# A change to a kernel

A Trainium2 kernel in Tile. Each change is traced through the code before it is run; then its result is given, and at the end why.

## The inputs

From the reference program:

~~~python
kernel_name = 'mk_xattn_ffn_d4_seqx_r8_e49e8a'
~~~

The reference program's inputs, by name, type and shape:

~~~text
x: float32 [8, 128, 128]
ctx_1024: float32 [8, 77, 128]
mask_Bx1xSxS2_if1: int32 [8, 1, 128, 77]
L0_xattn_w_q: float32 [128, 128]
L0_xattn_b_q: float32 [128]
L0_xattn_w_k: float32 [128, 128]
L0_xattn_b_k: float32 [128]
L0_xattn_w_v: float32 [128, 128]
L0_xattn_b_v: float32 [128]
L0_xattn_w_o: float32 [128, 128]
L0_xattn_b_o: float32 [128]
L0_ffn_gamma_x: float32 [128]
L0_ffn_gamma_slot: float32 [128]
L0_ffn_slot_embeds: float32 [8, 64, 128]
L0_ffn_w1: float32 [128, 512]
L0_ffn_w2: float32 [512, 128]
L1_xattn_ln_gamma: float32 [128]
L1_xattn_ln_beta: float32 [128]
L1_xattn_w_q: float32 [128, 1024]
L1_xattn_w_kv: float32 [128, 2048]
L1_xattn_w_out: float32 [1024, 128]
L1_xattn_b_out: float32 [128]
L1_xattn_gate: float32 [1]
L1_ffn_gate_w: float32 [128, 64]
L1_ffn_gate_b: float32 [64]
L1_ffn_w1: float32 [64, 128, 512]
L1_ffn_b1: float32 [64, 512]
L1_ffn_w2: float32 [64, 512, 128]
L1_ffn_b2: float32 [64, 128]
L2_xattn_Wq: float32 [128, 128]
L2_xattn_bq: float32 [128]
L2_xattn_Wk: float32 [128, 128]
L2_xattn_bk: float32 [128]
L2_xattn_Wv: float32 [128, 128]
L2_xattn_bv: float32 [128]
L2_xattn_Wo: float32 [128, 128]
L2_xattn_bo: float32 [128]
L2_xattn_g1: float32 [128]
L2_xattn_b1: float32 [128]
L2_xattn_W1: float32 [128, 512]
L2_xattn_bf1: float32 [512]
L2_xattn_W2: float32 [512, 128]
L2_xattn_bf2: float32 [128]
L2_xattn_g2: float32 [128]
L2_xattn_b2: float32 [128]
L2_ffn_Wqkv: float32 [6, 128, 3072]
L2_ffn_q_scale: float32 [6, 64]
L2_ffn_k_scale: float32 [6, 64]
L2_ffn_Wo: float32 [6, 1024, 128]
L2_ffn_ln_g: float32 [6, 128]
L2_ffn_ln_b: float32 [6, 128]
L2_ffn_W1: float32 [6, 128, 682]
L2_ffn_b1: float32 [6, 682]
L2_ffn_W2: float32 [6, 341, 128]
L2_ffn_b2: float32 [6, 128]
L3_xattn_ln_scale: float32 [128]
L3_xattn_ln_bias: float32 [128]
L3_xattn_Wq: float32 [128, 512]
L3_xattn_Wkv: float32 [128, 1024]
L3_xattn_Wo: float32 [512, 128]
L3_ffn_wqkv: float32 [2, 128, 1536]
L3_ffn_q_scale: float32 [2, 64]
L3_ffn_k_scale: float32 [2, 64]
L3_ffn_wo: float32 [2, 512, 128]
L3_ffn_ln_g: float32 [2, 128]
L3_ffn_ln_b: float32 [2, 128]
L3_ffn_w1: float32 [2, 128, 682]
L3_ffn_b1: float32 [2, 682]
L3_ffn_w2: float32 [2, 341, 128]
L3_ffn_b2: float32 [2, 128]
~~~

## The kernel

This version passes the check below. Parts that the changes do not touch are left out, as marked.

~~~python
# ... lines 1 to 4 stand in the diff
from concourse import mybir
from concourse.masks import make_identity
from concourse._compat import with_exitstack
F32 = mybir.dt.float32
BF16 = mybir.dt.bfloat16
I32 = mybir.dt.int32
U32 = mybir.dt.uint32
AF = mybir.ActivationFunctionType
ALU = mybir.AluOpType
AX = mybir.AxisListType
PSUM = bass.MemoryType.PSUM
DRAM = bass.MemoryType.DRAM
P = 128
B = 8
# ... lines 19 to 25 stand in the diff
        self.at, self.parts, self.n = {}, [], 0
    def add(self, name, a):
        a = np.asarray(a)
        a = a.reshape(a.shape[0], -1)
        self.at[name] = (self.n, a.shape[1])
        self.n += a.shape[1]
        self.parts.append(a)
    def array(self):
        return np.ascontiguousarray(np.concatenate(self.parts, axis=1))
def chunked(w):
    return w.reshape(-1, P, w.shape[-1]).transpose(1, 0, 2).reshape(P, -1)
def padded_rows(w, rows):
    out = np.zeros((rows,) + w.shape[1:], w.dtype)
    out[: w.shape[0]] = w
    return out
def gated_bias(b):
    return padded_rows_halves(b).reshape(6, P).T
def padded_rows_halves(b):
# ... lines 44 to 50 stand in the diff
    t = np.arange(P, dtype=np.float32)
    fr = t[:, None] * inv[None, :]
    fr = np.concatenate([fr, fr], -1)
    base = (half + np.float32(0.4 * 64)) / np.float32(1.4 * 64)
    power = (t - P // 2) / np.float32(window // 2)
    sc = base[None, :] ** power[:, None]
    sc = np.concatenate([sc, sc], -1)
    sign = np.where(np.arange(64) < 32, -1.0, 1.0).astype(np.float32)
    cos, sin = np.cos(fr), np.sin(fr) * sign
    return np.stack([8 * cos * sc, 8 * sin * sc, cos / sc, sin / sc], 1).astype(np.float32)
def shape_constants():
    c = Pack()
    p = np.arange(P)
    f = np.float32
    c.add("tri", (p[:, None] < p[None, :]).astype(f))
    c.add("shift", (p[:, None] == p[None, :] - 1).astype(f))
# ... lines 67 to 72 stand in the diff
    c.add("heads", (p[:, None] // 8 == np.arange(16)[None, :]).astype(f))
    inv = np.float32(1.0) / np.float32(10000.0) ** (np.arange(0, 8, 2, dtype=f) / np.float32(8))
    fr = np.repeat(p[:, None].astype(f) * inv[None, :], 2, axis=1)
    cos, sin = np.cos(fr), np.sin(fr) * np.tile(np.array([-1.0, 1.0], f), 4)
    s = f(1.0 / np.sqrt(8.0))
    c.add("rope", np.stack([cos * s, sin * s, cos, sin], 1).astype(f))
    c.add("xpos32", rotary_constants(32))
    c.add("xpos64", rotary_constants(64))
    return c
def laid_out(i):
    i = {k: np.asarray(v) for k, v in i.items()}
    cst = shape_constants()
    row = Pack()
# ... lines 86 to 92 stand in the diff
                 "L1_xattn_ln_gamma", "L1_xattn_ln_beta", "L3_xattn_ln_scale", "L3_xattn_ln_bias"):
        col.add(name, i[name].reshape(P, 1))
    col.add("L2_xattn_bf1", i["L2_xattn_bf1"].reshape(4, P).T)
    for m in ("L2_ffn", "L3_ffn"):
        col.add(m + "_ln_g", i[m + "_ln_g"].T)
        col.add(m + "_ln_b", i[m + "_ln_b"].T)
        col.add(m + "_b1", np.concatenate([gated_bias(b) for b in i[m + "_b1"]], 1))
    col.add("L1_ffn_b1", i["L1_ffn_b1"].reshape(NE, 4, P).transpose(2, 0, 1))
# ... lines 101 to 103 left out
    w0.add("L0_slots", chunked(i["L0_ffn_slot_embeds"].reshape(512, P)))
    w0.add("L0_w1", i["L0_ffn_w1"])
    w0.add("L0_w2", chunked(i["L0_ffn_w2"]))
    w1 = Pack()
    w1.add("L1_q", i["L1_xattn_w_q"])
    w1.add("L1_kv", i["L1_xattn_w_kv"])
    w1.add("L1_o", chunked(i["L1_xattn_w_out"]))
    w = Pack()
    w.add("L1_gate", i["L1_ffn_gate_w"])
    for name in ("Wq", "Wk", "Wv", "Wo", "W1"):
        w.add("L2_" + name, i["L2_xattn_" + name])
    w.add("L2_W2", chunked(i["L2_xattn_W2"]))
    w.add("L3_q", i["L3_xattn_Wq"])
# ... lines 117 to 124 stand in the diff
    experts = np.concatenate(
        [i["L1_ffn_w1"], i["L1_ffn_w2"].reshape(NE, 4, P, P).transpose(0, 2, 1, 3).reshape(NE, P, 512)], 2)
    arrays = {
        "x": i["x"], "mask": i["mask_Bx1xSxS2_if1"].reshape(B, P, KC),
        "ctxT": np.ascontiguousarray(i["ctx_1024"].reshape(B * KC, P).T),
        "cst": cst.array(), "row": row.array(), "col": col.array(), "w0": w0.array(), "w1": w1.array(),
        "w": w.array(),
        "experts": np.ascontiguousarray(experts), "expert_b2": i["L1_ffn_b2"],
        "l2a": l2a, "l2b": l2b, "l3a": l3a, "l3b": l3b,
    }
    return arrays, {"cst": cst.at, "row": row.at, "col": col.at, "w0": w0.at, "w1": w1.at, "w": w.at}
class Chip:
    def __init__(self, ctx, tc, a, at, early):
        self.tc, self.nc, self.a, self.at = tc, tc.nc, a, at
# ... lines 139 to 145 stand in the diff
        for h in range(2):
            nc.sync.dma_start(self.x[:, 4 * h : 4 * h + 4, :],
                              a["x"][4 * h : 4 * h + 4].rearrange("b s d -> s b d"))
        self.pack("col", self.keep)
        self.pack("w0", early)
        self.ctxT = self.keep.tile([P, B * KC], F32, name="ctxT_sb")
        nc.sync.dma_start(self.ctxT, a["ctxT"])
        self.pack("row", self.keep)
        self.pack("cst", self.keep)
        self.pack("w1", early)
        self.pack("w", self.keep)
        self.ident = self.keep.tile([P, P], F32, name="ident")
        make_identity(nc, self.ident)
        self.identb = self.keep.tile([P, P], BF16, name="identb")
        nc.vector.tensor_copy(self.identb, self.ident)
        self.ones = self.keep.tile([P, P], F32, name="ones")
        nc.gpsimd.memset(self.ones, 1.0)
        self.mhalf = self.keep.tile([P, 32], F32, name="mhalf")
        nc.gpsimd.memset(self.mhalf, -0.5)
    def pack(self, name, pool):
        src = self.a[name]
        t = pool.tile([P, src.shape[1]], F32, name="p_" + name)
        self.nc.sync.dma_start(t, src if src.shape[0] == P else src.to_broadcast([P, src.shape[1]]))
        self.packs[name] = t
# ... lines 170 to 177 stand in the diff
        self.turn ^= 1
        if self.turn:
            self.nc.vector.tensor_copy(out, in_)
        else:
            self.nc.scalar.copy(out, in_)
    def inv_root(self, out, v, n, least=None):
        nc = self.nc
        t = self.tiny.tile([P, n], F32, tag="var", name="var")
        if least is None:
            nc.gpsimd.tensor_scalar(t, v, EPS, None, ALU.add)
        else:
            nc.gpsimd.tensor_scalar(t, v, least, None, ALU.max)
        nc.gpsimd.tensor_tensor(out, t, self.mhalf[:, :n], ALU.pow)
    def normed(self, outs, ins):
        nc, n = self.nc, len(ins)
        mv = self.tiny.tile([P, n, 2], F32, tag="mv", name="mv")
        rstd = self.tiny.tile([P, n], F32, tag="rstd", name="rstd")
        for j, v in enumerate(ins):
            st = self.tiny.tile([P, 6], F32, tag="st", name="st")
            nc.vector.bn_stats(st, v)
            nc.vector.bn_aggr(mv[:, j, :], st)
        self.inv_root(rstd, mv[:, :, 1], n)
        for j, v in enumerate(ins):
            nc.vector.tensor_scalar(outs[j], v, mv[:, j, 0:1], rstd[:, j : j + 1], ALU.subtract, ALU.mult)
    def turned(self, ins, parts=P):
# ... lines 203 to 206 left out
    def x_half(self, h):
        return [self.x[:, 4 * h + j, :] for j in range(4)]
def spread(ap, n, at):
    ap = ap.unsqueeze(at)
    shape = list(ap.shape)
    shape[at] = n
    return ap.to_broadcast(shape)
def attend(c, pool, sc, nk, v, nh, av, by_head):
    nc = c.nc
    nm = c.tiny.tile([P, nh], F32, tag="nm", name="nm")
    nc.vector.tensor_reduce(nm, sc, AX.X, ALU.max, negate=True)
    pr = pool.tile([P, nh, nk], F32, tag="pr", name="pr", bufs=3)
# ... lines 219 to 224 left out
    tp = c.turned([pr[:, j, :] for j in range(nh)], nk)
# ... lines 226 to 239 left out
def attention_by_8(c, pool, b, qT, kT, v9, wo, bo, mask=None):
    nc = c.nc
    kb = pool.tile([P, 16, KC], F32, tag="kb", name="kb", bufs=2)
    nc.gpsimd.tensor_tensor(kb, spread(kT, 16, 1), spread(c.get("cst", "heads"), KC, 2), ALU.mult)
    av = c.bank("av", [P, 16, 9])
    for g in range(4):
        sc = c.bank("sc", [P, 4, KC])
        nc.tensor.matmul(sc, lhsT=qT, rhs=kb[:, 4 * g : 4 * g + 4, :], start=True, stop=True)
        src = sc
        if mask is not None:
            kept, fill = mask
# ... lines 251 to 256 left out
    oT = pool.tile([P, P], F32, tag="oT8", name="oT8", bufs=2)
# ... lines 258 to 266 left out
        ps = c.mm([KC, 4, P])
# ... lines 268 to 275 left out
def l0_xattn(c):
    nc, tc = c.nc, c.tc
    with tc.tile_pool(name="s_l0x", bufs=2, reuse_waits="tile") as pool, tc.tile_pool(
        name="s_l0x1", bufs=1, reuse_waits="tile"
    ) as once:
        mi = once.tile([P, B, KC], I32, name="mi")
        nc.sync.dma_start(mi, c.a["mask"].rearrange("b s k -> s b k"))
        mf = once.tile([P, B, KC], F32, name="mf")
        nc.vector.tensor_copy(mf, mi)
        fill = once.tile([P, B, KC], F32, name="fill")
        nc.vector.tensor_scalar(fill, mf, 0.0, -1e9, ALU.is_equal, ALU.mult)
        kept = once.tile([P, B, KC], F32, name="kept")
        nc.vector.tensor_scalar(kept, mf, 0.0, None, ALU.not_equal)
        kT = once.tile([P, B, KC], F32, name="kT")
        for h in range(2):
            ps = c.mm([P, 4 * KC])
            nc.tensor.matmul(ps, lhsT=c.get("w0", "L0_w_k"), rhs=c.ctxT[:, h * 4 * KC : (h + 1) * 4 * KC],
                             start=True, stop=True)
            nc.vector.tensor_scalar(kT[:, 4 * h : 4 * h + 4, :].rearrange("p b k -> p (b k)"), ps,
                                    c.get("col", "L0_xattn_b_k"), None, ALU.add)
        v9 = context_values_9(c, once, c.get("w0", "L0_w_v"), c.get("row", "L0_xattn_b_v"))
        for h in range(2):
            xh = pool.tile([P, 4, P], F32, name="xh")
            c.normed([xh[:, j, :] for j in range(4)], c.x_half(h))
            xT = pool.tile([P, 4, P], F32, name="xT")
            c.copy(xT, c.turned([xh[:, j, :] for j in range(4)]))
            ps = c.mm([P, 4 * P])
            nc.tensor.matmul(ps, lhsT=c.get("w0", "L0_w_q"), rhs=xT.rearrange("p b s -> p (b s)"),
                             start=True, stop=True)
            qT = pool.tile([P, 4 * P], F32, name="qT")
            nc.vector.tensor_scalar(qT, ps, c.get("col", "L0_xattn_b_q"), float(1.0 / np.sqrt(8.0)), ALU.add, ALU.mult)
            for j in range(4):
                b = 4 * h + j
                out = attention_by_8(c, pool, b, qT[:, j * P : (j + 1) * P], kT[:, b, :], v9[:, b],
                                     c.get("w0", "L0_w_o"), c.get("row", "L0_xattn_b_o"),
                                     (kept[:, b, :], fill[:, b, :]))
                nc.vector.tensor_tensor(c.x[:, b, :], c.x[:, b, :], out, ALU.add)
def row_scales(c, pool, src, n):
    nc = c.nc
    sq = pool.tile([P, n, P], F32, tag="rms_sq", name="rms_sq")
    nc.gpsimd.tensor_tensor(sq, src, src, ALU.mult)
    ss = c.tiny.tile([P, n], F32, tag="ss", name="ss")
# ... lines 318 to 322 left out
def l0_ffn(c):
    nc, tc = c.nc, c.tc
    with tc.tile_pool(name="s_l0f", bufs=2, reuse_waits="tile") as pool, tc.tile_pool(
        name="s_l0f1", bufs=1, reuse_waits="tile"
    ) as once:
        se = c.get("w0", "L0_slots").rearrange("p (c d) -> p c d", d=P)
        r = row_scales(c, pool, se, 4)
        sn = once.tile([P, 4, P], F32, name="sn")
# ... lines 331 to 339 left out
            xh = pool.tile([P, 4, P], F32, name="xh")
# ... lines 341 to 375 left out
        w2 = c.get("w0", "L0_w2").rearrange("p (c d) -> p c d", d=P)
        for b in range(B):
            hT = pool.tile([P, 4, 512], F32, tag="hT", name="hT")
# ... lines 379 to 393 left out
def attention_by_64(c, pool, b, qT, kb, v, nch, nk, wo, bias=None, mask=None, by_head=False):
# ... lines 395 to 397 left out
        sc = c.bank("sc", [P, 4, nk])
# ... lines 399 to 404 left out
        av = c.bank("av", [P, 4, 65])
        attend(c, pool, sc, nk, lambda j: v[:, 4 * g + j, :], 4, av, by_head)
        divided(c, o[:, 4 * g : 4 * g + 4, :], av, 4, 64)
    of = o.rearrange("p h d -> p (h d)")
    oT = pool.tile([P, nch, P], F32, tag="oT64", name="oT64", bufs=2)
# ... lines 410 to 417 left out
def xattn_64(c, name, nch, wq, wkv, wo, gamma, beta, bias, finish):
    nc, tc = c.nc, c.tc
    inner = nch * P
    with tc.tile_pool(name=name, bufs=2, reuse_waits="tile") as pool, tc.tile_pool(
        name=name + "1", bufs=1, reuse_waits="tile"
# ... lines 423 to 441 left out
            xh = pool.tile([P, 4, P], F32, name="xh")
# ... lines 443 to 447 left out
            qT = pool.tile([P, nch, 4 * P], F32, name="qT", bufs=1)
# ... lines 449 to 458 left out
def l1_xattn(c):
    nc = c.nc
    tg = c.keep.tile([P, 1], F32, name="tg")
    nc.scalar.activation(tg, c.get("row", "L1_xattn_gate"), AF.Tanh)
    def finish(b, out):
        nc.vector.scalar_tensor_tensor(c.x[:, b, :], out, tg, c.x[:, b, :], ALU.mult, ALU.add)
    xattn_64(c, "s_l1x", 8, c.get("w1", "L1_q"), c.get("w1", "L1_kv"), c.get("w1", "L1_o").rearrange("p (c d) -> p c d", d=P),
             c.get("col", "L1_xattn_ln_gamma"), c.get("col", "L1_xattn_ln_beta"),
             c.get("row", "L1_xattn_b_out"), finish)
def l3_xattn(c):
    nc = c.nc
    def finish(b, out):
        nc.vector.tensor_tensor(c.x[:, b, :], c.x[:, b, :], out, ALU.add)
    xattn_64(c, "s_l3x", 4, c.get("w", "L3_q"), c.get("w", "L3_kv"),
             c.get("w", "L3_o").rearrange("p (c d) -> p c d", d=P),
             c.get("col", "L3_xattn_ln_scale"), c.get("col", "L3_xattn_ln_bias"), None, finish)
def l1_ffn(c, wpool):
    nc, tc = c.nc, c.tc
    G = 2
    with tc.tile_pool(name="s_l1f", bufs=2, reuse_waits="tile") as pool, tc.tile_pool(
        name="s_l1f1", bufs=1, reuse_waits="tile"
    ) as once, tc.tile_pool(name="s_l1fd", bufs=1, space=DRAM) as dram:
        n_rows = NE * CAP + B * P * TOPK
        rows = dram.tile([n_rows, P], F32, name="expert_rows")
        ys = dram.tile([NE * CAP, P], F32, name="expert_ys")
# ... lines 484 to 487 left out
        b2 = once.tile([NE, P], F32, name="b2")
        nc.sync.dma_start(b2, c.a["expert_b2"])
        xh = once.tile([P, B, P], F32, name="xh_all")
# ... lines 491 to 496 left out
                nc.tensor.matmul(lp[:, 4 * h + j, :], lhsT=c.ident, rhs=c.get("row", "L1_ffn_gate_b"),
                                 start=True, stop=False)
# ... lines 499 to 518 left out
            nc.vector.tensor_tensor(hot[:, k], spread(c.get("cst", "iota"), B, 1),
                                    ef[:, :, k : k + 1].to_broadcast([P, B, NE]), ALU.is_equal)
# ... lines 521 to 523 left out
        before = once.tile([P, B, NE], F32, name="before")
# ... lines 525 to 528 left out
        nc.tensor.matmul(pp, lhsT=c.get("cst", "tri"), rhs=chosen, start=True, stop=False)
# ... lines 530 to 567 left out
        slots = once.tile([P, NE * CAP], F32, name="slots")
# ... lines 569 to 611 left out
def rope_8(c, pool, out, src, which, n, parts):
    nc = c.nc
    tab = c.get("cst", "rope", 16 * which, 16)[:parts]
    t1 = pool.tile([P, n * 16, 8], F32, tag="rope1", name="rope1")
    t2 = pool.tile([P, n * 16, 8], F32, tag="rope2", name="rope2")
# ... lines 617 to 620 left out
    for k in range(2):
        st = tab[:, 8:16].rearrange("p (i t) -> p i t", t=2)[:, :, k]
# ... lines 623 to 626 left out
def l2_xattn(c):
    nc, tc = c.nc, c.tc
    with tc.tile_pool(name="s_l2x", bufs=2, reuse_waits="tile") as pool, tc.tile_pool(
        name="s_l2x1", bufs=1, reuse_waits="tile"
    ) as once:
        kT = once.tile([P, B, KC], F32, name="kT")
# ... lines 633 to 639 left out
            nc.vector.tensor_tensor(kt[:KC], ps, spread(c.get("row", "L2_xattn_bk")[:KC], 4, 1), ALU.add)
# ... lines 641 to 647 left out
        w2 = c.get("w", "L2_W2").rearrange("p (c d) -> p c d", d=P)
        for h in range(2):
            xh = pool.tile([P, 4, P], F32, name="xh")
# ... lines 651 to 657 left out
            nc.vector.tensor_tensor(qt, ps, spread(c.get("row", "L2_xattn_bq"), 4, 1), ALU.add)
            qr = pool.tile([P, 4, P], F32, tag="qr", name="qr")
            rope_8(c, pool, qr, qt, 0, 4, P)
            qT = pool.tile([P, 4, P], F32, name="qT")
# ... lines 662 to 672 left out
            hT = pool.tile([P, 4, 4 * P], F32, name="hT")
# ... lines 674 to 677 left out
                nc.vector.tensor_scalar(hT[:, k, :], ps, c.get("col", "L2_xattn_bf1", k, 1), 0.0, ALU.add, ALU.max)
# ... lines 679 to 681 left out
                nc.tensor.matmul(out, lhsT=c.ident, rhs=c.get("row", "L2_xattn_bf2"), start=True, stop=False)
# ... lines 683 to 689 left out
def affine_norm(c, out, src, g, b):
    c.normed([out[:, j, :] for j in range(4)], [src[:, j, :] for j in range(4)])
    c.nc.gpsimd.tensor_tensor(out, out, spread(c.get("row", g), 4, 1), ALU.mult)
    c.nc.gpsimd.tensor_tensor(out, out, spread(c.get("row", b), 4, 1), ALU.add)
def rotated(c, pool, out, ps, cos, sin):
    nc = c.nc
    sq = pool.tile([P, 8, 64], F32, tag="sq", name="sq")
    nc.scalar.activation(sq, ps, AF.Square)
    ss = c.tiny.tile([P, 8], F32, tag="ss8", name="ss8")
    nc.vector.tensor_reduce(ss, sq, AX.X, ALU.add)
    r = c.tiny.tile([P, 8], F32, tag="r8", name="r8")
    c.inv_root(r, ss, 8, 1e-24)
    t1 = pool.tile([P, 8, 64], F32, tag="rot1", name="rot1")
    nc.vector.tensor_tensor(t1, ps, spread(cos, 8, 1), ALU.mult)
    t2 = pool.tile([P, 8, 64], F32, tag="rot2", name="rot2")
    nc.vector.tensor_tensor(t2.rearrange("p h (t d) -> p h t d", t=2),
                            ps.rearrange("p h (t d) -> p h t d", t=2)[:, :, ::-1, :],
# ... lines 707 to 713 stand in the diff
        name="s1_" + name, bufs=1, reuse_waits="tile"
    ) as once:
        band = once.tile([P, 4, P], BF16, name="band")
        nc.vector.tensor_copy(band, spread(c.get("cst", f"band{window}"), 4, 1))
        kbs = [once.tile([P, nch, 2, P], F32, name=f"kb{i}") for i in range(2)]
        for kb in kbs:
            nc.gpsimd.memset(kb[64:128, :, 0, :], 0.0)
            nc.gpsimd.memset(kb[0:64, :, 1, :], 0.0)
        vs = [values_with_ones(c, once, P, [1, nh, 65], f"v{i}")[:, 0] for i in range(2)]
        y = once.tile([P, B, P], F32, name="y_res")
        for h in range(2):
            c.normed([y[:, 4 * h + j, :] for j in range(4)], c.x_half(h))
        xpos = c.get("cst", f"xpos{window}").rearrange("p (k d) -> p k d", d=64)
        for l in range(depth):
            wqkv = wpool.tile([P, 3 * inner], F32, tag="wqkv", name="wqkv")
            nc.sync.dma_start(wqkv, wa[l])
# ... lines 730 to 737 stand in the diff
                nc.gpsimd.tensor_tensor(rot[:, 2 * k, :], xpos[:, 2 * k, :], s, ALU.mult)
                for t in range(2):
                    lo, hi = 32 * t, 32 * (1 - t)
                    nc.gpsimd.tensor_tensor(rot[:, 2 * k + 1, lo : lo + 32], xpos[:, 2 * k + 1, lo : lo + 32],
                                            s[:, hi : hi + 32], ALU.mult)
            for h in range(2):
                hs = pool.tile([P, 4, P], F32, tag="hs", name="hs")
                tp = c.turned([y[:, 4 * h + j, :] for j in range(4)])
                nc.vector.tensor_copy(hs[0:64], tp[0:64])
                nc.gpsimd.memset(hs[64:128, :, 0:1], 0.0)
                nc.scalar.copy(hs[64:128, :, 1:P], tp[64:128, :, 0 : P - 1])
                for j in range(4):
                    b = 4 * h + j
                    kb, v = kbs[b % 2], vs[b % 2]
                    qT = pool.tile([P, nch, P], F32, tag="qT", name="qT")
                    for kind in range(2):
                        for g in range(nch // 4):
# ... lines 755 to 757 left out
                            t = pool.tile([P, 8, 64], F32, tag="qk", name="qk")
                            rotated(c, pool, t, ps, rot[:, 2 * kind, :], rot[:, 2 * kind + 1, :])
                            tf = t.rearrange("p h d -> p (h d)")
                            tp = c.turned([tf[:, k * P : (k + 1) * P] for k in range(4)])
# ... lines 762 to 771 left out
                    out = attention_by_64(c, pool, b, lambda k: qT[:, k, :], lambda k: kb[:, k], v, nch, P, wo,
                                          mask=band, by_head=True)
                    nc.vector.tensor_tensor(y[:, b, :], y[:, b, :], out, ALU.add)
            for h in range(2):
                ps = c.mm([P, 4, 64])
                nc.tensor.matmul(ps, lhsT=c.get("cst", "shift"), rhs=y[:, 4 * h : 4 * h + 4, 64:P], start=True, stop=True)
                sh = pool.tile([P, 4, P], F32, tag="sh", name="sh")
                nc.gpsimd.tensor_copy(sh[:, :, 0:64], y[:, 4 * h : 4 * h + 4, 0:64])
                nc.scalar.copy(sh[:, :, 64:P], ps)
                sn = pool.tile([P, 4, P], F32, tag="sn", name="sn")
                c.normed([sn[:, j, :] for j in range(4)], [sh[:, j, :] for j in range(4)])
                hT = pool.tile([P, 4, P], F32, tag="hT", name="hT")
                nc.vector.tensor_scalar(hT, c.turned([sn[:, j, :] for j in range(4)]),
                                        c.get("col", name + "_ln_g", l, 1), c.get("col", name + "_ln_b", l, 1),
                                        ALU.mult, ALU.add)
                hf = hT.rearrange("p b s -> p (b s)")
# ... lines 788 to 794 stand in the diff
                    pa = c.bank("sc", [P, 4 * P])
                    nc.tensor.matmul(pa[:m], lhsT=w1[:, lo : lo + m], rhs=hf, start=True, stop=True)
                    nc.vector.scalar_tensor_tensor(act[:m, k, :], pa[:m], c.get("col", name + "_b1", 6 * l + k, 1)[:m],
                                                   gl[:m], ALU.add, ALU.mult)
# ... lines 799 to 827 stand in the diff
    import concourse.bacc as _bacc
    from concourse.bass_utils import run_bass_kernel_spmd as _run
    arrays, at = laid_out(inputs)
    nc = _bacc.Bacc("TRN2", target_bir_lowering=False, num_devices=1)
    arrays = {f"in_{n}_dram": v for n, v in arrays.items()}
    a = {n[3:-5]: nc.dram_tensor(n, v.shape, mybir.dt.from_np(v.dtype), kind="ExternalInput").ap()
         for n, v in arrays.items()}
    out = nc.dram_tensor("out_0_dram", (B, P, P), F32, kind="ExternalOutput").ap()
# ... lines 836 to 839 left out
~~~

## The check

Each version is built for the chip and then run in the instruction-level simulator with its race detector on. The run must end, and the outputs must be finite and agree with the reference within bounds. A version can fail by a data race, a semaphore race, a deadlock, NaN or inf, wrong values, a read of memory that it has not written, or a refusal by the build. The simulator fills memory that was never written with NaN and refuses most reads of bytes that still belong to an earlier tile. Tile gives a tile its slot at its first write; tiles of one tag take their slots in the order in which the code first writes them, while other ready work may be reordered; a deadlock over slots is found when the kernel is built.

## Change 1, to the kernel above

~~~diff
--- before.py
+++ after.py
@@ -1,4 +1,5 @@
-from contextlib import ExitStack
+import heapq
+from contextlib import ExitStack, contextmanager
 import numpy as np
 import concourse.bass as bass
 import concourse.tile as tile
@@ -19,7 +20,8 @@
 KC = 77
 EPS = 1e-5
 HID = 341
-HCH = [(0, 128), (128, 128), (256, 85)]
+HB = HID + 1
+HCH = [(0, 128), (128, 128), (256, 86)]
 NE, CAP, TOPK = 64, 64, 3
 class Pack:
     def __init__(self):
@@ -44,7 +46,11 @@
     out = np.zeros((2, 3 * P), b.dtype)
     out[0, :HID] = b[:HID]
     out[1, :HID] = b[HID:]
+    out[:, HID] = 1 / 16, 16
     return out
+def with_unit(u):
+    z = np.zeros((u.shape[0], 1), u.dtype)
+    return np.concatenate([u[:, :HID], z, u[:, HID:], z], 1)
 def rotary_constants(window):
     half = np.arange(0, 64, 2, dtype=np.float32)
     inv = (np.float32(1.0) / np.float32(10000.0) ** (half / np.float32(64))).astype(np.float32)
@@ -67,6 +73,7 @@
     for w in (32, 64):
         d = p[:, None] - p[None, :]
         c.add(f"band{w}", np.where((d >= 0) & (d <= w), 0.0, -1e30).astype(f))
+        c.add(f"bandT{w}", np.where((d <= 0) & (d >= -w), 0.0, -1e30).astype(f))
     c.add("iota", np.broadcast_to(np.arange(NE, dtype=f), (P, NE)))
     t = np.arange(B)[None, :, None] * P + p[:, None, None]
     c.add("spare", (NE * CAP + t * TOPK + np.arange(TOPK)[None, None, :]).astype(f))
@@ -86,7 +93,7 @@
     for name in ("L0_xattn_b_v", "L0_xattn_b_o", "L1_xattn_b_out", "L1_xattn_gate", "L1_ffn_gate_b",
                  "L2_xattn_bq", "L2_xattn_bk", "L2_xattn_bv", "L2_xattn_bo", "L2_xattn_g1",
                  "L2_xattn_b1", "L2_xattn_bf2", "L2_xattn_g2", "L2_xattn_b2", "L2_ffn_q_scale",
-                 "L2_ffn_k_scale", "L2_ffn_b2", "L3_ffn_q_scale", "L3_ffn_k_scale", "L3_ffn_b2"):
+                 "L2_ffn_k_scale", "L3_ffn_q_scale", "L3_ffn_k_scale"):
         row.add(name, i[name].reshape(1, -1))
     col = Pack()
     for name in ("L0_xattn_b_q", "L0_xattn_b_k", "L0_ffn_gamma_x", "L0_ffn_gamma_slot",
@@ -117,8 +124,8 @@
     w.add("L3_kv", i["L3_xattn_Wkv"])
     w.add("L3_o", chunked(i["L3_xattn_Wo"]))
     def local(m, qkv, wo, a, b):
-        rest = [np.concatenate([chunked(o), u, chunked(padded_rows(d, 3 * P))], 1)
-                for o, u, d in zip(i[m + wo], i[m + a], i[m + b])]
+        rest = [np.concatenate([chunked(o), with_unit(u), chunked(padded_rows(np.concatenate([d, e[None]]), 3 * P))], 1)
+                for o, u, d, e in zip(i[m + wo], i[m + a], i[m + b], i[m + "b2"])]
         return np.ascontiguousarray(i[m + qkv]), np.stack(rest)
     l2a, l2b = local("L2_ffn_", "Wqkv", "Wo", "W1", "W2")
     l3a, l3b = local("L3_ffn_", "wqkv", "wo", "w1", "w2")
@@ -139,7 +146,6 @@
         nc = self.nc
         self.keep = ctx.enter_context(tc.tile_pool(name="keep", bufs=1))
         self.tiny = ctx.enter_context(tc.tile_pool(name="tiny", bufs=6))
-        self.ps = ctx.enter_context(tc.tile_pool(name="ps", bufs=2, space=PSUM))
         self.turn = 0
         self.packs = {}
         self.x = self.keep.tile([P, B, P], F32, name="x_res")
@@ -170,8 +176,13 @@
     def get(self, pack, name, lo=0, n=None):
         o, size = self.at[pack][name]
         return self.packs[pack][:, o + lo : o + (size if n is None else lo + n)]
-    def bank(self, tag, shape, bufs=2):
-        return self.ps.tile(shape, F32, tag=tag, name=tag, bufs=bufs)
+    @contextmanager
+    def banks(self, name, **bufs):
+        with self.tc.tile_pool(name=name, bufs=1, space=PSUM, reuse_waits="tile") as self.ps:
+            self.bufs = bufs
+            yield
+    def bank(self, tag, shape):
+        return self.ps.tile(shape, F32, tag=tag, name=tag, bufs=self.bufs[tag])
     def mm(self, shape):
         return self.bank("mm", shape)
     def copy(self, out, in_):
@@ -707,7 +718,7 @@
                             spread(sin.rearrange("p (t d) -> p t d", t=2), 8, 1), ALU.mult)
     nc.gpsimd.tensor_tensor(t1, t1, t2, ALU.add)
     nc.gpsimd.tensor_tensor(out, t1, spread(r, 64, 2), ALU.mult)
-def local_layers(c, name, depth, nch, window, wa, wb, wpool):
+def local_layers_any(c, name, depth, nch, window, wa, wb, wpool):
     nc, tc = c.nc, c.tc
     nh, inner = 2 * nch, nch * P
     with tc.tile_pool(name="s_" + name, bufs=2, reuse_waits="tile") as pool, tc.tile_pool(
@@ -730,8 +741,8 @@
             wr = wpool.tile([P, wb.shape[2]], F32, tag="wrest", name="wrest")
             nc.sync.dma_start(wr, wb[l])
             wo = wr[:, 0:inner].rearrange("p (c d) -> p c d", d=P)
-            w1 = wr[:, inner : inner + 2 * HID]
-            w2 = wr[:, inner + 2 * HID :].rearrange("p (c d) -> p c d", d=P)
+            w1 = wr[:, inner : inner + 2 * HB]
+            w2 = wr[:, inner + 2 * HB :].rearrange("p (c d) -> p c d", d=P)
             rot = pool.tile([P, 4, 64], F32, tag="rot", name="rot")
             for k, sname in enumerate(("_q_scale", "_k_scale")):
                 s = c.get("row", name + sname, 64 * l, 64)
@@ -788,7 +799,7 @@
                 act = pool.tile([P, 3, 4 * P], F32, tag="act", name="act")
                 for k, (lo, m) in enumerate(HCH):
                     pg = c.mm([P, 4 * P])
-                    nc.tensor.matmul(pg[:m], lhsT=w1[:, HID + lo : HID + lo + m], rhs=hf, start=True, stop=True)
+                    nc.tensor.matmul(pg[:m], lhsT=w1[:, HB + lo : HB + lo + m], rhs=hf, start=True, stop=True)
                     gl = pool.tile([P, 4 * P], F32, tag="gl", name="gl")
                     nc.scalar.activation(gl[:m], pg[:m], AF.Gelu, bias=c.get("col", name + "_b1", 6 * l + 3 + k, 1)[:m],
                                          scale=1.0)
@@ -799,29 +810,416 @@
                 for j in range(4):
                     b = 4 * h + j
                     out = c.bank("av", [P, P])
-                    nc.tensor.matmul(out, lhsT=c.ident, rhs=c.get("row", name + "_b2", P * l, P), start=True, stop=False)
                     for k, (lo, m) in enumerate(HCH):
                         nc.tensor.matmul(out, lhsT=act[:m, k, j * P : (j + 1) * P], rhs=w2[:m, k, :],
-                                         start=False, stop=(k == 2))
+                                         start=(k == 0), stop=(k == 2))
                     nc.vector.tensor_tensor(y[:, b, :], y[:, b, :], out, ALU.add)
         for h in range(2):
             nc.gpsimd.tensor_tensor(c.x[:, 4 * h : 4 * h + 4, :], c.x[:, 4 * h : 4 * h + 4, :],
                                     y[:, 4 * h : 4 * h + 4, :], ALU.add)
+class Val:
+    def __init__(self, tag, make):
+        self.tag, self.make, self.got, self.left = tag, make, None, 0
+        self.writer, self.readers = None, []
+    def __call__(self):
+        if self.got is None:
+            self.got = self.make()
+        return self.got
+class Step:
+    def __init__(self, rank, ns, emit, mode):
+        self.rank, self.ns, self.emit, self.mode = rank, ns, emit, mode
+        self.wants, self.gives, self.vals, self.opens = 0, [], [], []
+        self.ready, self.start, self.engine = 0.0, None, None
+class Plan:
+    TAIL = {"PE": 230.0, "DVE": 130.0, "ACT": 160.0, "POOL": 110.0, "SP": 2000.0}
+    SAME = {"PE": 0.0, "DVE": 110.0, "ACT": 130.0, "POOL": 50.0, "SP": 0.0}
+    DRAIN = 110.0
+    TABLE = 1290.0
+    def __init__(self, tc, rooms):
+        self.tc, self.rooms, self.steps = tc, dict(rooms), []
+    def fixed(self, tile):
+        return Val(None, lambda: tile)
+    def val(self, tag, make):
+        return Val(tag, make)
+    def add(self, ns, emit, reads=(), writes=(), mode=None):
+        s = Step(len(self.steps), ns, emit, mode)
+        before = set()
+        for v in reads:
+            if v.writer is not None:
+                before.add(v.writer)
+        for v in writes:
+            if v.writer is None and v.tag is not None:
+                s.opens.append(v)
+            if v.writer is not None:
+                before.add(v.writer)
+            before.update(v.readers)
+        for v in reads:
+            v.readers.append(s)
+        for v in writes:
+            v.writer, v.readers = s, []
+        s.vals = list({id(v): v for v in (*reads, *writes) if v.tag is not None}.values())
+        for v in s.vals:
+            v.left += 1
+        for d in before:
+            d.gives.append(s)
+        s.wants = len(before)
+        self.steps.append(s)
+    def arranged(self):
+        rooms, free = self.rooms, dict.fromkeys(self.TAIL, 0.0)
+        mode = dict.fromkeys(self.TAIL)
+        came = {e: [] for e in self.TAIL}
+        times = [0.0]
+        done, coming = [], []
+        def offer(s):
+            heapq.heappush(coming, (s.ready, s.rank, s))
+            heapq.heappush(times, s.ready)
+        for s in self.steps:
+            if not s.wants:
+                offer(s)
+        back = []
+        while times:
+            t = heapq.heappop(times)
+            while back and back[0][0] <= t:
+                rooms[heapq.heappop(back)[2]] += 1
+            while coming and coming[0][0] <= t:
+                s = heapq.heappop(coming)[2]
+                for e in s.ns:
+                    heapq.heappush(came[e], (s.rank, s))
+            for e in free:
+                if free[e] > t:
+                    continue
+                kept, pick = [], None
+                while came[e]:
+                    rank, s = heapq.heappop(came[e])
+                    if s.start is not None:
+                        continue
+                    need = {}
+                    for v in s.opens:
+                        need[v.tag] = need.get(v.tag, 0) + 1
+                    if all(rooms[k] >= n for k, n in need.items()):
+                        pick = s
+                        break
+                    kept.append((rank, s))
+                for k in kept:
+                    heapq.heappush(came[e], k)
+                if pick is None:
+                    continue
+                s = pick
+                for v in s.opens:
+                    rooms[v.tag] -= 1
+                ns = s.ns[e]
+                if s.mode is not None:
+                    if mode[e] is not None and mode[e] != s.mode:
+                        ns += self.DRAIN if e == "PE" else self.TABLE
+                    mode[e] = s.mode
+                s.start, s.engine = t, e
+                free[e] = t + ns
+                heapq.heappush(times, free[e])
+                done.append(s)
+                end = free[e] + self.TAIL[e]
+                for v in s.vals:
+                    v.left -= 1
+                    if not v.left:
+                        heapq.heappush(back, (end, s.rank, v.tag))
+                        heapq.heappush(times, end)
+                for g in s.gives:
+                    same = len(g.ns) == 1 and e in g.ns
+                    g.ready = max(g.ready, free[e] + (self.SAME if same else self.TAIL)[e])
+                    g.wants -= 1
+                    if not g.wants:
+                        offer(g)
+        assert len(done) == len(self.steps), f"{len(done)} of {len(self.steps)} steps, rooms {rooms}"
+        return done
+    def emit(self):
+        with self.tc.manual_schedule():
+            for s in self.arranged():
+                s.emit(s.engine)
+class Local:
+    def __init__(self, c, name, depth, nch, window, wa, wb, wpool, pool, once):
+        self.c, self.name, self.nch, self.pool = c, name, nch, pool
+        self.wa, self.wb, self.wpool, self.inner = wa, wb, wpool, nch * P
+        nc = c.nc
+        self.band = once.tile([P, 4, P], BF16, name="band")
+        nc.vector.tensor_copy(self.band, spread(c.get("cst", f"bandT{window}"), 4, 1))
+        self.xpos = c.get("cst", f"xpos{window}").rearrange("p (k d) -> p k d", d=64)
+        self.y = once.tile([P, B, P], F32, name="y_res")
+        for h in range(2):
+            c.normed([self.y[:, 4 * h + j, :] for j in range(4)], c.x_half(h))
+        self.sizes = {}
+        rooms = dict(c.bufs)
+        rooms.update(self.BUFS)
+        self.plan = Plan(c.tc, rooms)
+        self.ys = [self.plan.fixed(self.y[:, b, :]) for b in range(B)]
+        for l in range(depth):
+            self.weights(l)
+            for h in range(2):
+                hs = self.shifted(h)
+                for j in range(4):
+                    self.attention(4 * h + j, hs, j)
+                self.gated(l, h)
+        self.plan.emit()
+        for h in range(2):
+            nc.gpsimd.tensor_tensor(c.x[:, 4 * h : 4 * h + 4, :], c.x[:, 4 * h : 4 * h + 4, :],
+                                    self.y[:, 4 * h : 4 * h + 4, :], ALU.add)
+    BUFS = {"w": 2, "wr": 2, "rot": 2, "hs": 2, "sq": 2, "t1": 8, "t2": 3, "ss": 3, "ir_x": 3, "ir_r": 3, "ir_t": 3, "qk": 3,
+            "qT": 6, "v": 6, "pr": 4, "ln": 2, "rec": 2, "oT": 3, "sh": 2, "sn": 2, "st": 2, "mv": 2, "va": 2, "hT": 2,
+            "gl": 3, "act": 3}
+    def tile(self, tag, shape):
+        pool = self.pool
+        return self.plan.val(tag, lambda: pool.tile(shape, F32, tag=tag, name=tag, bufs=self.BUFS[tag]))
+    def bank(self, tag, shape):
+        c = self.c
+        return self.plan.val(tag, lambda: c.bank(tag, shape))
+    def copy(self, out, in_, reads, writes, ns=500, dve=None):
+        nc = self.c.nc
+        def emit(e):
+            if e == "ACT":
+                nc.scalar.copy(out(), in_())
+            else:
+                nc.vector.tensor_copy(out(), in_())
+        self.plan.add({"ACT": ns} if dve is None else {"ACT": ns, "DVE": dve}, emit, reads, writes)
+    def turn(self, v, reads, parts=4):
+        c, nc = self.c, self.c.nc
+        tp = self.bank("tp", [P, 4, P])
+        def emit(e):
+            for k in range(parts):
+                nc.tensor.transpose(tp()[:, k, :], v(k), c.ident)
+        self.plan.add({"PE": 490}, emit, reads, [tp], "full")
+        return tp
+    def weights(self, l):
+        c, nc, inner, plan = self.c, self.c.nc, self.inner, self.plan
+        wa, wb, xpos = self.wa, self.wb, self.xpos
+        n = wb.shape[2]
+        wq = plan.val("w", lambda: self.wpool.tile([P, 3 * inner], F32, tag="wqkv", name="wqkv"))
+        wr = plan.val("wr", lambda: self.wpool.tile([P, n], F32, tag="wrest", name="wrest"))
+        plan.add({"SP": 6000}, lambda e: nc.sync.dma_start(wq(), wa[l]), [], [wq])
+        plan.add({"SP": 5000}, lambda e: nc.sync.dma_start(wr(), wb[l]), [], [wr])
+        self.wqkv, self.wr = wq, wr
+        self.wo = lambda: wr()[:, 0:inner].rearrange("p (c d) -> p c d", d=P)
+        self.w1 = lambda: wr()[:, inner : inner + 2 * HB]
+        self.w2 = lambda: wr()[:, inner + 2 * HB :].rearrange("p (c d) -> p c d", d=P)
+        rot = self.tile("rot", [P, 4, 64])
+        def emit(e):
+            for k, sname in enumerate(("_q_scale", "_k_scale")):
+                s = c.get("row", self.name + sname, 64 * l, 64)
+                nc.gpsimd.tensor_tensor(rot()[:, 2 * k, :], xpos[:, 2 * k, :], s, ALU.mult)
+                for t in range(2):
+                    lo, hi = 32 * t, 32 * (1 - t)
+                    nc.gpsimd.tensor_tensor(rot()[:, 2 * k + 1, lo : lo + 32],
+                                            xpos[:, 2 * k + 1, lo : lo + 32], s[:, hi : hi + 32], ALU.mult)
+        plan.add({"POOL": 2000}, emit, [], [rot])
+        self.rot = rot
+    def shifted(self, h):
+        nc, plan = self.c.nc, self.plan
+        hs = self.tile("hs", [P, 4, P])
+        y = self.y
+        tp = self.turn(lambda k: y[:, 4 * h + k, :], self.ys[4 * h : 4 * h + 4])
+        plan.add({"POOL": 150}, lambda e: nc.gpsimd.memset(hs()[64:128, :, 0:1], 0.0), [], [hs])
+        self.copy(lambda: hs()[0:64], lambda: tp()[0:64], [tp], [hs])
+        self.copy(lambda: hs()[64:128, :, 1:P], lambda: tp()[64:128, :, 0 : P - 1], [tp], [hs])
+        return hs
+    def projected(self, hs, j, o):
+        nc = self.c.nc
+        ps, wqkv = self.bank("mm", [P, 512]), self.wqkv
+        self.plan.add({"PE": 860}, lambda e: nc.tensor.matmul(
+            ps(), lhsT=hs()[:, j, :], rhs=wqkv()[:, o : o + 512], start=True, stop=True), [hs, wqkv], [ps], "full")
+        return ps
+    def queries_keys(self, hs, j):
+        c, nc, plan, nch, inner, rot = self.c, self.c.nc, self.plan, self.nch, self.inner, self.rot
+        ng = nch // 4
+        n = 16 * ng
+        ss = self.tile("ss", [P, n])
+        ts = []
+        for kind in range(2):
+            for g in range(ng):
+                ps = self.projected(hs, j, kind * inner + g * 512)
+                sq, t1, t2 = self.tile("sq", [P, 8, 64]), self.tile("t1", [P, 8, 64]), self.tile("t2", [P, 8, 64])
+                lo = 8 * (kind * ng + g)
+                def emits(ps=ps, sq=sq, t1=t1, t2=t2, lo=lo, kind=kind):
+                    heads = lambda: ps().rearrange("p (h d) -> p h d", d=64)
+                    halves = lambda v: v.rearrange("p h (t d) -> p h t d", t=2)
+                    sin = lambda: spread(rot()[:, 2 * kind + 1, :].rearrange("p (t d) -> p t d", t=2), 8, 1)
+                    yield lambda e: nc.scalar.activation(sq(), heads(), AF.Square)
+                    yield lambda e: nc.vector.tensor_tensor(t1(), heads(), spread(rot()[:, 2 * kind, :], 8, 1),
+                                                            ALU.mult)
+                    yield lambda e: nc.vector.tensor_tensor(halves(t2()), halves(heads())[:, :, ::-1, :], sin(),
+                                                            ALU.mult)
+                    yield lambda e: nc.vector.tensor_reduce(ss()[:, lo : lo + 8], sq(), AX.X, ALU.add)
+                    yield lambda e: nc.gpsimd.tensor_tensor(t1(), t1(), t2(), ALU.add)
+                e = emits()
+                plan.add({"ACT": 500}, next(e), [ps], [sq])
+                plan.add({"DVE": 600}, next(e), [ps, rot], [t1])
+                plan.add({"DVE": 600}, next(e), [ps, rot], [t2])
+                plan.add({"DVE": 600}, next(e), [sq], [ss])
+                plan.add({"POOL": 1300}, next(e), [t1, t2], [t1])
+                ts.append(t1)
+        r = self.inv_root(ss, n)
+        out = []
+        for i in range(2 * ng):
+            t, t1 = self.tile("qk", [P, 8, 64]), ts[i]
+            plan.add({"POOL": 1005}, lambda e, t=t, t1=t1, i=i: nc.gpsimd.tensor_tensor(
+                t(), t1(), spread(r()[:, 8 * i : 8 * i + 8], 64, 2), ALU.mult), [t1, r], [t])
+            tp = self.turn(lambda k, t=t: t().rearrange("p h d -> p (h d)")[:, k * P : (k + 1) * P], [t])
+            qT = self.tile("qT", [P, 4, P])
+            self.copy(qT, tp, [tp], [qT])
+            out.append(qT)
+        return out[:ng], out[ng:]
+    def inv_root(self, ss, n):
+        nc, plan = self.c.nc, self.plan
+        xh, r = self.tile("ir_x", [P, n]), self.tile("ir_r", [P, n])
+        plan.add({"DVE": 110}, lambda e: nc.vector.tensor_scalar(xh(), ss(), 1e-24, -0.5, ALU.max, ALU.mult), [ss], [xh])
+        plan.add({"DVE": 110}, lambda e: nc.vector.tensor_scalar(
+            r().bitcast(I32), xh().bitcast(I32), -0.5, float(0x5F3759DF - 2**30 - 2**22), ALU.mult, ALU.add), [xh], [r])
+        for _ in range(3):
+            t = self.tile("ir_t", [P, n])
+            plan.add({"DVE": 110}, lambda e, t=t: nc.vector.tensor_tensor(t(), r(), r(), ALU.mult), [r], [t])
+            plan.add({"DVE": 110}, lambda e, t=t: nc.vector.tensor_tensor(t(), t(), xh(), ALU.mult), [t, xh], [t])
+            plan.add({"DVE": 110}, lambda e, t=t: nc.vector.scalar_tensor_tensor(
+                r(), t(), 1.5, r(), ALU.add, ALU.mult), [t, r], [r])
+        return r
+    def values(self, hs, j):
+        out = []
+        for g in range(self.nch // 4):
+            ps = self.projected(hs, j, 2 * self.inner + g * 512)
+            v = self.tile("v", [P, 512])
+            self.copy(v, ps, [ps], [v])
+            out.append(v)
+        return out
+    def attention(self, b, hs, j):
+        c, nc, plan, nch = self.c, self.c.nc, self.plan, self.nch
+        qTs, kTs = self.queries_keys(hs, j)
+        vs = self.values(hs, j)
+        wo, wr, y = self.wo, self.wr, self.ys[b]
+        oTs = []
+        for g in range(nch // 4):
+            qT, kT, v = qTs[g], kTs[g], vs[g]
+            sc = [self.bank("sc", [P, 4, P]) for _ in range(2)]
+            def scores(e, sc=sc, qT=qT, kT=kT):
+                for s in range(2):
+                    nc.tensor.matmul(sc[s](), lhsT=c.identb, rhs=self.band, start=True, stop=False)
+                for k in range(4):
+                    for s in range(2):
+                        lo = 64 * s
+                        nc.tensor.matmul(sc[s]()[:, k, :], lhsT=kT()[lo : lo + 64, k, :], rhs=qT()[lo : lo + 64, k, :],
+                                         start=False, stop=(k == 3))
+            plan.add({"PE": 1450}, scores, [qT, kT], sc, "full")
+            prs = []
+            for s in range(2):
+                pr = self.tile("pr", [P, 4, P])
+                plan.add({"ACT": 500}, lambda e, pr=pr, s=s, sc=sc: nc.scalar.activation(pr(), sc[s](), AF.Exp),
+                         [sc[s]], [pr], "exp")
+                prs.append(pr)
+            sm, av = self.bank("sm", [P, 4, P]), self.bank("av", [P, 4, P])
+            def sums(e, sm=sm, prs=prs):
+                for s in range(2):
+                    nc.tensor.matmul(sm()[64 * s : 64 * s + 64], lhsT=c.ones[:, 0:64], rhs=prs[s](), start=True,
+                                     stop=True)
+            def outputs(e, av=av, prs=prs, v=v):
+                for k in range(4):
+                    for s in range(2):
+                        h = 2 * k + s
+                        nc.tensor.matmul(av()[64 * s : 64 * s + 64, k, :], lhsT=v()[:, 64 * h : 64 * h + 64],
+                                         rhs=prs[s]()[:, k, :], start=True, stop=True)
+            plan.add({"PE": 900}, sums, prs, [sm], "columns")
+            plan.add({"PE": 900}, outputs, [*prs, v], [av], "columns")
+            ln, rec, oT = self.tile("ln", [P, 4, P]), self.tile("rec", [P, 4, P]), self.tile("oT", [P, 4, P])
+            plan.add({"ACT": 500}, lambda e, ln=ln, sm=sm: nc.scalar.activation(ln(), sm(), AF.Ln), [sm], [ln], "exp")
+            plan.add({"ACT": 500}, lambda e, ln=ln, rec=rec: nc.scalar.activation(rec(), ln(), AF.Exp, scale=-1.0),
+                     [ln], [rec], "exp")
+            plan.add({"DVE": 600}, lambda e, av=av, rec=rec, oT=oT: nc.vector.tensor_tensor(oT(), av(), rec(), ALU.mult),
+                     [av, rec], [oT])
+            oTs.append(oT)
+        out = self.bank("mm", [P, P])
+        for g, oT in enumerate(oTs):
+            def project(e, g=g, oT=oT):
+                for k in range(4):
+                    nc.tensor.matmul(out(), lhsT=oT()[:, k, :], rhs=wo()[:, 4 * g + k, :],
+                                     start=(g == 0 and k == 0), stop=(4 * g + k == nch - 1))
+            plan.add({"PE": 890}, project, [oT, wr], [out], "full")
+        plan.add({"DVE": 195}, lambda e: nc.vector.tensor_tensor(y(), y(), out(), ALU.add), [out, y], [y])
+    def gated(self, l, h):
+        c, nc, plan, y, name = self.c, self.c.nc, self.plan, self.y, self.name
+        ys, w1, w2, wr = self.ys[4 * h : 4 * h + 4], self.w1, self.w2, self.wr
+        ps = self.bank("mm", [P, 4, 64])
+        plan.add({"PE": 430}, lambda e: nc.tensor.matmul(
+            ps(), lhsT=c.get("cst", "shift"), rhs=y[:, 4 * h : 4 * h + 4, 64:P], start=True, stop=True), ys, [ps], "full")
+        sh = self.tile("sh", [P, 4, P])
+        plan.add({"POOL": 500}, lambda e: nc.gpsimd.tensor_copy(sh()[:, :, 0:64], y[:, 4 * h : 4 * h + 4, 0:64]), ys, [sh])
+        self.copy(lambda: sh()[:, :, 64:P], ps, [ps], [sh], 330)
+        sn = self.tile("sn", [P, 4, P])
+        st, mv, va = self.tile("st", [P, 4, 6]), self.tile("mv", [P, 4, 2]), self.tile("va", [P, 8])
+        for k in range(4):
+            plan.add({"DVE": 180}, lambda e, k=k: nc.vector.bn_stats(st()[:, k, :], sh()[:, k, :]), [sh], [st])
+        for k in range(4):
+            plan.add({"DVE": 85}, lambda e, k=k: nc.vector.bn_aggr(mv()[:, k, :], st()[:, k, :]), [st], [mv])
+        plan.add({"POOL": 330}, lambda e: nc.gpsimd.tensor_scalar(va()[:, 0:4], mv()[:, :, 1], EPS, None, ALU.add),
+                 [mv], [va])
+        plan.add({"POOL": 1040}, lambda e: nc.gpsimd.tensor_tensor(va()[:, 4:8], va()[:, 0:4], c.mhalf[:, 0:4], ALU.pow),
+                 [va], [va])
+        for k in range(4):
+            plan.add({"DVE": 257}, lambda e, k=k: nc.vector.tensor_scalar(
+                sn()[:, k, :], sh()[:, k, :], mv()[:, k, 0:1], va()[:, 4 + k : 5 + k], ALU.subtract, ALU.mult),
+                [sh, mv, va], [sn])
+        hT = self.tile("hT", [P, 4, P])
+        tp = self.turn(lambda k: sn()[:, k, :], [sn])
+        plan.add({"DVE": 600}, lambda e: nc.vector.tensor_scalar(
+            hT(), tp(), c.get("col", name + "_ln_g", l, 1), c.get("col", name + "_ln_b", l, 1), ALU.mult, ALU.add),
+            [tp], [hT])
+        hf = lambda: hT().rearrange("p b s -> p (b s)")
+        bias = lambda k: c.get("col", name + "_b1", 6 * l + k, 1)
+        pgs, gls, acts = [], [], []
+        for k, (lo, m) in enumerate(HCH):
+            pg = self.bank("mm", [P, 4 * P])
+            plan.add({"PE": 860}, lambda e, pg=pg, lo=lo, m=m: nc.tensor.matmul(
+                pg()[:m], lhsT=w1()[:, HB + lo : HB + lo + m], rhs=hf(), start=True, stop=True), [hT, wr], [pg], "full")
+            pgs.append(pg)
+            gls.append(self.tile("gl", [P, 4 * P]))
+        def gates(e):
+            for k, (lo, m) in enumerate(HCH):
+                nc.scalar.activation(gls[k]()[:m], pgs[k]()[:m], AF.Gelu, bias=bias(3 + k)[:m], scale=1.0)
+        plan.add({"ACT": 1600}, gates, pgs, gls, "gelu")
+        for k, (lo, m) in enumerate(HCH):
+            pa, act, gl = self.bank("mm", [P, 4 * P]), self.tile("act", [P, 4 * P]), gls[k]
+            plan.add({"PE": 860}, lambda e, pa=pa, lo=lo, m=m: nc.tensor.matmul(
+                pa()[:m], lhsT=w1()[:, lo : lo + m], rhs=hf(), start=True, stop=True), [hT, wr], [pa], "full")
+            plan.add({"DVE": 750}, lambda e, k=k, m=m, pa=pa, act=act, gl=gl: nc.vector.scalar_tensor_tensor(
+                act()[:m], pa()[:m], bias(k)[:m], gl()[:m], ALU.add, ALU.mult), [pa, gl], [act])
+            acts.append(act)
+        out = self.bank("mm", [P, 4, P])
+        for j in range(4):
+            def down(e, j=j):
+                for k, (lo, m) in enumerate(HCH):
+                    nc.tensor.matmul(out()[:, j, :], lhsT=acts[k]()[:m, j * P : (j + 1) * P], rhs=w2()[:m, k, :],
+                                     start=(k == 0), stop=(k == 2))
+            plan.add({"PE": 670}, down, [*acts, wr], [out], "full")
+        plan.add({"DVE": 600}, lambda e: nc.vector.tensor_tensor(
+            y[:, 4 * h : 4 * h + 4, :], y[:, 4 * h : 4 * h + 4, :], out(), ALU.add), [out, *ys], ys)
+def local_layers(c, name, depth, nch, window, wa, wb, wpool):
+    with c.tc.tile_pool(name="s_" + name, bufs=2, reuse_waits="tile") as pool, c.tc.tile_pool(
+        name="s1_" + name, bufs=1, reuse_waits="tile"
+    ) as once:
+        Local(c, name, depth, nch, window, wa, wb, wpool, pool, once)
 @with_exitstack
 def tile_layers(ctx: ExitStack, tc: tile.TileContext, a, at, out):
     nc = tc.nc
     with tc.tile_pool(name="w_early", bufs=1, side="right") as early:
         c = Chip(ctx, tc, a, at, early)
-        l0_xattn(c)
-        l0_ffn(c)
-        l1_xattn(c)
+        with c.banks("ps0", mm=2, tp=2, sc=2, av=2):
+            l0_xattn(c)
+            l0_ffn(c)
+            l1_xattn(c)
     with tc.tile_pool(name="w_experts", bufs=8, side="right", reuse_waits="tile") as we:
-        l1_ffn(c, we)
+        with c.banks("ps1", mm=2, tp=2, sc=2, av=2):
+            l1_ffn(c, we)
     with tc.tile_pool(name="w_local", bufs=2, side="right", reuse_waits="tile") as wl:
-        l2_xattn(c)
-        local_layers(c, "L2_ffn", 6, 8, 32, a["l2a"], a["l2b"], wl)
-        l3_xattn(c)
-        local_layers(c, "L3_ffn", 2, 4, 64, a["l3a"], a["l3b"], wl)
+        with c.banks("ps2", mm=2, tp=2, sc=2, av=2):
+            l2_xattn(c)
+        with c.banks("ps3", mm=3, tp=1, sc=2, av=1, sm=1):
+            local_layers(c, "L2_ffn", 6, 8, 32, a["l2a"], a["l2b"], wl)
+        with c.banks("ps4", mm=2, tp=2, sc=2, av=2):
+            l3_xattn(c)
+        with c.banks("ps5", mm=3, tp=1, sc=2, av=1, sm=1):
+            local_layers(c, "L3_ffn", 2, 4, 64, a["l3a"], a["l3b"], wl)
     for h in range(2):
         nc.sync.dma_start(out[4 * h : 4 * h + 4].rearrange("b s d -> s b d"), c.x[:, 4 * h : 4 * h + 4, :])
 def kernel(**inputs):
~~~

### Trace

1. The diff, in order.
   - Imports: `heapq`, `contextmanager`.
   - `HB = 342`; the last `HCH` chunk becomes 86 rows.
   - `padded_rows_halves` fills index 341 with 1/16 (value) and 16 (gate). `with_unit` adds a zero column per half.
   - `cst` gains `bandT32` and `bandT64`. `row` loses both `ffn_b2`.
   - `local` appends b2 as row 341 of the down weight.
   - The PSUM pool `ps` becomes scoped `banks`, with counts per tag.
   - The old function is renamed `local_layers_any`, offsets moved to `HB`.
   - New classes: `Val`, `Step`, `Plan`, `Local`. `tile_layers` opens ps0 to ps5.

2. Does the folded bias give b2 exactly once? Hidden index 341 is chunk 2, partition 341-256=85, inside m=86. The gate column is zero with bias 16, so Gelu gives 16. The value is 0+1/16, and the product is 1. Row 85 of chunk 2 of `w2` is `e[None]`. The down chain now starts with `start=(k == 0)`. `wrest` is inner+684+384 wide, and its slices split at `inner + 2 * HB`. Shapes: 682+2=684, and 341+1=342 rows padded to 384. The removed `row` names are read only by the removed line. Consistent.

3. PSUM count. ps0, ps1, ps2, ps4: 2+2+2+2=8 banks. ps3, ps5: 3+1+2+1+1=8. The largest tile, `[P, 4, P]` F32, is 2048 bytes, one bank. The scopes do not overlap, since each `with` closes first.

4. SBUF in L2, in bytes per partition.
   - Pool: rot 2048, hs 4096, sq 4096, t1 16384, t2 6144, four small root tags 1536, qk 6144, qT 12288, v 12288, pr 8192, ln 4096, rec 4096, oT 6144, sh 4096, sn 4096, hT 4096, gl 6144, act 6144, statistics about 0.5 K. About 112.6 K in all.
   - `once`: 1024+4096=5120. Weights: 2·12288 + 2·8368 = 41312.
   - `keep`: about 40 K (w 14592, row about 10500, cst about 5700, x 4096, ctxT 2464, the rest small).
   - The sum is near 199 K plus `tiny`, a few K, against roughly 212992 usable. The margin exceeds 5 KiB.

5. Can the planned order claim a slot still owned? A room is taken at `rooms[v.tag] -= 1` and returned only when `v.left` is 0 and the end time has passed, so every declared user is already in `done`. Are all users declared? `project` and `down` use `wr` and list it; the t1 and t2 steps list `rot`; `projected` lists `wqkv`; `outputs` lists `*prs, v`; the last add lists `out, *ys`. No closure touches an unlisted tagged value. Loop variables are bound as defaults or are local to one call.

6. Are dependencies complete? `add` collects the writer for reads, and writer plus readers for writes. For `hs`: the memset opens it, and the two copies follow as later writers. `ys[b]`: the attention add writes it; `gated` reads all four and writes them; the next layer's `shifted` reads them. Heap tuples carry unique ranks, so `Step` objects are never compared.

7. Can rooms lock? `gates` opens three `gl` at once with 3 rooms, and holds three `mm` as `pgs`. `gl` frees through `pa`, which needs `mm`, free once `gates` ends. Attention `out` can hold one `mm` from g=0 to g=1. Its g=1 side still needs the `v` projection, and that projection could meet two `pgs` holding the rest. That projection is ready with `hs`, together with its g=0 twin, and ranks next to it, while `out` opens only after scores, exp, sums, ln, exp and multiply. So the combination needs a long delay of one projection. For t1: 4 per batch, 8 rooms, picked by rank. The heuristic cannot be fully run by hand; a failure would stop at `assert len(done) == len(self.steps)`. No cycle was found.

8. Scores. `lhsT=kT[...]`, `rhs=qT[...]` give key on partitions and query on columns. `bandT` allows key-query in [-w, 0], which matches `band` transposed. The identity matmul with `start=True` sets bits over all 512 columns; the k matmuls add with `start=False`. Row halves 0 and 64 go to different banks, `sc[0]` and `sc[1]`, so the Trainium skill's PSUM warning about different row tiles in one bank of one tiling mode is avoided. Stop is set only for k=3; the same skill page measures `last_mm` as without effect.

9. Exp without subtracting the maximum: does it overflow? q and k are unit vectors, with factor 8. The xpos ratio is base^((tq-tk)/(w/2)), at most 1 in the band. Scores stay within about 8 in size, exp at most about 2981. Out of band, about 2e4 times 8 is lost beside -1e30, giving 0. The diagonal keeps every sum positive, so `Ln` is finite.

10. Sums and outputs. `sm[64s:64s+64]` receives the key sum replicated over 64 partitions. `av[64s:64s+64, k, :]` receives head 2k+s as [dim, query]. Both are K=128, M=64 column tiles, on disjoint quadrants of one bank, and each output is a single `start=True` matmul. Clearing bits there harms no open sum. `oT` multiplies one PSUM operand by one SBUF operand, and its layout matches `wo` chunk 4g+k.

11. `inv_root`: xh = -x/2. As int32 its bits are bits(x) - 2^23 - 2^31. Times -0.5 this is 2^30 + 2^22 - bits/2. Adding the constant leaves 0x5F3759DF - bits/2, the intended seed. The fp32 ALU rounds near 2^30 by at most some tens of units, harmless. Newton: t = -x r²/2, r = (t+1.5) r, three times. At x=1e-24, r² is 1e24, finite. Slices 8i of `ss` match i = kind·ng+g.

12. `down` writes four column groups of one bank in turn. Each chain is complete before the next `start` clears bits, and the data remain. `project` for g=0 and g=1 shares a bank that no other step writes in between.

13. Weighing: the folded bias, mask, layout, root seed, banks and space all close. The riskiest access is slot reuse under the hand-made order, closed by `if all(rooms[k] >= n for k, n in need.items())` together with the return of rooms only after the last user. What remains is the room heuristic, int32 arithmetic through `bitcast`, and acceptance of `manual_schedule`. The forecast is a pass.

Verdict before the run: it passes the check (chance of passing: 77 in 100).

### Result

The version passed the check.

## Why change 1 passed

A near version deadlocked:

~~~text
DeadlockException: Deadlock detected!
Tile wrest_5541 (needed by I-5542, InstDMACopy from kernel.py::996) is waiting for a slot of tag 'wrest' (without tag= or offset=, a tile's tag is its name) of pool 'w_local' (bufs=2); all of that tag's slots are held by wrest_5453, wrest_5492.
If the tiles on a line above must be live at the same time, raise bufs= for their tag or give some of them another tag.
  line 1234, in kernel: with tile.TileContext(nc) as tc:
~~~

From that version to this one:

~~~diff
--- before.py
+++ after.py
@@ -962,5 +962,5 @@
             nc.gpsimd.tensor_tensor(c.x[:, 4 * h : 4 * h + 4, :], c.x[:, 4 * h : 4 * h + 4, :],
                                     self.y[:, 4 * h : 4 * h + 4, :], ALU.add)
-    BUFS = {"w": 2, "rot": 2, "hs": 2, "sq": 2, "t1": 8, "t2": 3, "ss": 3, "ir_x": 3, "ir_r": 3, "ir_t": 3, "qk": 3,
+    BUFS = {"w": 2, "wr": 2, "rot": 2, "hs": 2, "sq": 2, "t1": 8, "t2": 3, "ss": 3, "ir_x": 3, "ir_r": 3, "ir_t": 3, "qk": 3,
             "qT": 6, "v": 6, "pr": 4, "ln": 2, "rec": 2, "oT": 3, "sh": 2, "sn": 2, "st": 2, "mv": 2, "va": 2, "hT": 2,
             "gl": 3, "act": 3}
@@ -992,5 +992,5 @@
         n = wb.shape[2]
         wq = plan.val("w", lambda: self.wpool.tile([P, 3 * inner], F32, tag="wqkv", name="wqkv"))
-        wr = Val(None, lambda: self.wpool.tile([P, n], F32, tag="wrest", name="wrest"))
+        wr = plan.val("wr", lambda: self.wpool.tile([P, n], F32, tag="wrest", name="wrest"))
         plan.add({"SP": 6000}, lambda e: nc.sync.dma_start(wq(), wa[l]), [], [wq])
         plan.add({"SP": 5000}, lambda e: nc.sync.dma_start(wr(), wb[l]), [], [wr])
~~~

The likeliest break is the hand-made order meeting slots. A weights DMA has no reads, so `arranged` offers it at time 0, and only a busy SP and the room count hold it back. Here `wr = plan.val("wr", ...)` has a tag, so `add` puts it in `s.opens`, and `if all(rooms[k] >= n for k, n in need.items())` refuses a third load until a room returns. `"wr": 2` equals the pool's `bufs=2`. The room comes back only when `v.left` reaches 0, after the last listed user: `project`, the `w1` matmuls or `down`.

The near version made `wr` with `Val(None, ...)` and had no `"wr"` room. Its DMA opened nothing in the plan, so once SP was free, a further `wrest` load could be placed ahead of readers of the first two. With L2's six layers, SP could take that load after two pairs of 6000 and 5000 ns, at 22000 ns in the plan's model (by hand, not run). The message shows `wrest_5541` waiting while `wrest_5453` and `wrest_5492` hold both slots. Under `manual_schedule` the releasing readers likely wait for a `wqkv` load that stands behind it on SP. The message gives the slot rule; the code shows why the order broke it. The build stopped, so nothing reached a chip.

The trace in hindsight. Step 5 decided it, together with the room check that step 13 names: declared users, and rooms returned after the last one. Step 5 did not single out the untagged load as the danger, but its reasons cover it.

Step 9 is false in "q and k are unit vectors": `rot` also multiplies in `_q_scale` and `_k_scale`, whose values are not printed. So "Scores stay within about 8" and the 2981 do not follow from the code. The run shows finite outputs for the test's inputs only.

The result settles step 7's open room heuristic for this build, since the `assert` held, and step 13's doubts about `bitcast` and `manual_schedule` in the simulator. Step 4's `keep` total was partly an estimate; the build found space.

To carry over. When a kernel fixes its own instruction order with its own slot counts, check that each tile that its steps first write, DMA-loaded weights included, carries a counted tag whose number does not exceed the slots of that tag (the tile's own `bufs`, or the pool's where it gives none), and that each of its users is listed before the slot is given back.
